# A change to a kernel

A Trainium2 kernel in raw Bass. Each change is traced through the code before it is run; then its result is given, and at the end why.

## The inputs

From the reference program:

~~~python
kernel_name = 'mk_adaln_d1_jaxref_r8_71baa8'
_drawn_inputs = setup_inputs
def setup_inputs(seed: int=0):
    np.random.seed(seed)
    _w = jnp.asarray
    def _L0_attn_setup():
        import jax, jax.numpy as jnp
        import numpy as np
        HIDDEN = 256
        KEY = 256
        EPS = 1e-05
        key = jax.random.key(seed)
        k1, k2, k3 = jax.random.split(key, 3)
        B, S = (4, 256)
        x = jax.random.normal(k1, (B, S, HIDDEN), dtype=jnp.float32)
        bq = 1.0 / np.sqrt(HIDDEN)
        qkv = jax.random.uniform(k2, (HIDDEN, KEY * 3), minval=-bq, maxval=bq, dtype=jnp.float32)
        bo = 1.0 / np.sqrt(KEY)
        o_proj = jax.random.uniform(k3, (KEY, HIDDEN), minval=-bo, maxval=bo, dtype=jnp.float32)
        gamma = jnp.ones((HIDDEN,), dtype=jnp.float32)
        beta = jnp.zeros((HIDDEN,), dtype=jnp.float32)
        return {'x': x, 'qkv': qkv, 'o_proj': o_proj, 'gamma': gamma, 'beta': beta}
    _L0_attn_in = _L0_attn_setup()
    def _L0_ffn_setup():
        import jax, jax.numpy as jnp
        import numpy as np
        TOP_K = 4
        key = jax.random.key(seed)
        ks = jax.random.split(key, 8)
        B, S, D, E, H, HS = (2, 256, 256, 16, 128, 512)
        scaled = lambda k, shape, fan: jax.random.normal(k, shape, jnp.float32) * fan ** (-0.5)
        return {'x': jax.random.normal(ks[0], (B, S, D), jnp.float32), 'w_router': scaled(ks[1], (D, E), D), 'we1': scaled(ks[2], (E, D, H), D), 'we3': scaled(ks[3], (E, D, H), D), 'we2': scaled(ks[4], (E, H, D), H), 'ws1': scaled(ks[5], (D, HS), D), 'ws3': scaled(ks[6], (D, HS), D), 'ws2': scaled(ks[7], (HS, D), HS)}
    _L0_ffn_in = _L0_ffn_setup()
    _L0_c = _w((lambda *s: np.random.randn(*s).astype(np.float32) * 0.05)(2, 256))
    _L0_wmod = _w((lambda *s: np.random.randn(*s).astype(np.float32) * 0.05)(256, 6 * 256) * 256 ** (-0.5))
    _d = {'L0_attn_x': _L0_attn_in['x'], 'L0_attn_qkv': _L0_attn_in['qkv'], 'L0_attn_o_proj': _L0_attn_in['o_proj'], 'L0_attn_gamma': _L0_attn_in['gamma'], 'L0_attn_beta': _L0_attn_in['beta'], 'L0_ffn_w_router': _L0_ffn_in['w_router'], 'L0_ffn_we1': _L0_ffn_in['we1'], 'L0_ffn_we3': _L0_ffn_in['we3'], 'L0_ffn_we2': _L0_ffn_in['we2'], 'L0_ffn_ws1': _L0_ffn_in['ws1'], 'L0_ffn_ws3': _L0_ffn_in['ws3'], 'L0_ffn_ws2': _L0_ffn_in['ws2'], 'L0_c': _L0_c, 'L0_wmod': _L0_wmod}
    _x0 = _d['L0_attn_x']
    _d['L0_attn_x'] = jax.random.normal(jax.random.fold_in(jax.random.key(seed), 1), (2, 1024, 256), dtype=_x0.dtype)
    del _x0
    return _d
def setup_inputs(seed=0):
    import zlib
    import numpy as np
    out = dict(_drawn_inputs(seed))
    spreads = {'L0_attn_gamma': (1.0, 0.6), 'L0_attn_beta': (0.0, 0.8)}
    factors = {'L0_attn_qkv': 5.127,
     'L0_attn_o_proj': 5.288,
     'L0_ffn_w_router': 3.585,
     'L0_ffn_we1': 3.366,
     'L0_ffn_we3': 3.273,
     'L0_ffn_we2': 3.227,
     'L0_ffn_ws1': 7.321,
     'L0_ffn_ws3': 6.899,
     'L0_ffn_ws2': 6.845}
    for name, (base, spread) in spreads.items():
        noise = np.random.default_rng([zlib.crc32(name.encode()), seed]).standard_normal(out[name].shape)
        drawn = base * np.exp(spread * noise) if base else spread * noise
        out[name] = jnp.asarray(drawn.astype(out[name].dtype))
    for name, factor in factors.items():
        out[name] = (out[name] * factor).astype(out[name].dtype)
    return out
~~~

## The kernel

This version passes the check below. Parts that the changes do not touch are left out, as marked.

~~~python
from contextlib import ExitStack
import concourse.bass as bass
from concourse import mybir
F32 = mybir.dt.float32
F32R = mybir.dt.float32r
I32 = mybir.dt.int32
U32 = mybir.dt.uint32
ALU = mybir.AluOpType
ACT = mybir.ActivationFunctionType
AX = mybir.AxisListType
PE_ENGINE, SP_ENGINE, DVE_ENGINE = mybir.EngineType.PE, mybir.EngineType.SP, mybir.EngineType.DVE
P = 128
D = 256
DC = D // P
B, S = 2, 1024
T = B * S
NT = S // P
TILES = B * NT
# ... lines 19 to 26 left out
BT = TB // P
# ... lines 28 to 37 left out
FIRST = -5
LAST = TILES
KEY_SLOTS = NT + 2
# ... lines 41 to 49 left out
LOAD_OF = {e: n for n, (first, end) in enumerate(LOADS) for e in range(first, end)}
# ... lines 51 to 64 left out
def slot_of(t):
    return t if t < KEY_SLOTS else t - KEY_SLOTS
def key_runs(first, end):
    runs = []
    for t in range(first, end):
        if runs and slot_of(t) == runs[-1][1] + runs[-1][2]:
            runs[-1][2] += 1
        else:
            runs.append([t - first, slot_of(t), 1])
    return runs
def units_of(t):
    row, i = divmod(t, NT)
    first = row * UNITS + (i if i < BT else BT + 2 * (i - BT))
    return [(first + n // BT, n, min(BT, i + 1 - n)) for n in range(0, i + 1, BT)]
UNITS = BT + 2 * (NT - BT)
PT_RING = 3
def tile_of_unit(u):
    row, v = divmod(u, UNITS)
    return row * NT + (v if v < BT else BT + (v - BT) // 2)
NG = TILES // BT
# ... lines 85 to 94 left out
POWERS = {}
for _group in (g for s in range(FIRST, LAST + 2) for g in norms_of(s)):
    _count = len(set(POWERS.values())) + 1
    for _norm in _group:
        POWERS[_norm] = _count
# ... lines 100 to 106 stand in the diff
    ctx = ExitStack()
    with ctx:
        def sem(name):
            return ctx.enter_context(nc.semaphore(name))
        ORIGIN = (nc.sbuf_base + 31) // 32 * 32
# ... lines 112 to 114 left out
        def at(name, where, shape, dt=F32):
# ... lines 116 to 134 left out
        xn = at("xn", A + 8192, [P, 2, D])
        xf = at("xf", A + 8704, [P, 2, DC, P])
# ... lines 137 to 172 left out
        xs_own = [at(f"xs_own{n}", where, [P, ROW]) for n, where in enumerate(
# ... lines 174 to 176 left out
        y_in = [at(f"y_in{k}", where, [P, TILES, D]) for k, where in enumerate(
# ... lines 178 to 180 left out
        ident = sb("ident", [P, P])
# ... lines 182 to 188 left out
        earlier = sb("earlier", [P, P])
# ... lines 190 to 193 left out
        h2f = sb("h2f", [P, 2, DC, P])
# ... lines 195 to 230 left out
        places = sb("places", [1, 2 * NTL + NTL], I32)
        assert ORIGIN + 4 * free[0] <= nc.sbuf_usable_end, (ORIGIN + 4 * free[0], nc.sbuf_usable_end)
        def r_part(at_, n):
            return rpool[:, at_:at_ + n]
        KS = KEY_SLOTS * P
# ... lines 236 to 243 stand in the diff
        pT_lo = r_part(12800, 1536).rearrange("p (u k) -> p u k", k=BANK)
        wqk_hi = r_part(14336, 512).rearrange("p (c d) -> p c d", c=DC)
# ... lines 246 to 259 stand in the diff
            return ps[:, 2 * (t % 2):2 * (t % 2) + 2, :].rearrange("p b n -> p (b n)")[:, 0:(t % NT + 1) * P]
        def pv_out(t):
            if t == TILES - 1:
                return ps[:, Y1, 0:D]
            return ps[:, 2 * (t % 2) + 1, 0:D]
        LG_AT, RANK_AT, COUNT_AT = D, D + 4 * E, D + 8 * E
        def pv_side(t, at_, n):
            bank = Y1 if t == TILES - 1 else 2 * (t % 2) + 1
# ... lines 268 to 284 left out
        s_wqk_hi, s_wqk_lo, s_wvo_hi, s_wvo_lo = (sem(n) for n in ("wqk_hi", "wqk_lo", "wvo_hi", "wvo_lo"))
        tl = {n: sem("t_" + n) for n in (
            "bn1", "stat1", "u", "h", "bn2", "stat2", "xlo", "negmax", "vqlo", "ptlo", "rinv", "x1", "bn3", "stat3",
            "hlo",
            "shift2", "shift3", "rmul", "resid", "z2", "h2row", "lg",
            "xT", "vq", "scores", "pT", "h2T", "pv",
            "xn", "xf", "xhi", "exp", "vqhi", "pthi", "h2f", "hhi")}
        s_veps, s_rstd = sem("variance_eps"), sem("inverse_std")
        s_q, s_qhi, s_qlo = (sem(n) for n in ("query_mm", "query_hi", "query_lo"))
        def inverted(eng, n, t):
            eng.wait_ge(s_rstd, POWERS[n, t])
        def done(eng, stage_, t):
            if t >= 0:
                eng.wait_ge(tl[stage_], t + 1)
        s_rt, s_shifted, s_rexp, s_lg_mm, s_rank_read = (sem(n) for n in (
            "router_chain", "shifted", "router_exp", "last_logits_mm", "rank_read"))
# ... lines 301 to 311 left out
        s_rxT, s_rxhi, s_rxlo, s_rgu, s_rsilu, s_rg, s_rgT, s_rghi, s_rglo, s_rdown, s_ry = (sem("r_" + n) for n in (
            "xT", "xhi", "xlo", "gate_up", "silu", "g", "gT", "ghi", "glo", "down", "y"))
# ... lines 314 to 318 left out
        def load_routed(eng, first, end, sem_):
            for c in range(DC):
                rows = slice(c * P, (c + 1) * P)
# ... lines 322 to 338 left out
        def _(sp):
            with nc.allow_non_contiguous_dma(reason="small column loads"):
                sp.dma_start(cols[:, 2:2 + B, :], c_in.rearrange("b (c p) -> p b c", p=P)).then_inc(s_ld_c, 16)
            def token_tile(t):
                done(sp, "resid", t - 4)
                sp.dma_start(x_in[:, t % 4, :], x_t[t // NT, t % NT]).then_inc(s_x[t % 4], 16)
# ... lines 345 to 433 left out
        def _(pool):
            nc.gpsimd.memset(eps[:], EPS).then_inc(s_eps, 1)
            nc.gpsimd.memset(ident[:], 1.0).then_inc(s_const, 1)
# ... lines 437 to 478 left out
            def mean_shift(n, t):
                j = place_of(n, t)
                inverted(pool, n, t)
                nc.gpsimd.tensor_scalar(shift[:, n - 1, t % 4:t % 4 + 1], mv[:, n - 1, j, 0:1],
                                        rstd[:, n - 1, j:j + 1], -1.0, ALU.mult, ALU.mult
                                        ).then_inc(tl[f"shift{n}"], 1)
            def residual(t):
                done(pool, "h", t)
                if t % NT == 0:
                    pool.wait_ge(s_ga, t // NT + 1)
                nc.gpsimd.tensor_tensor(x1[:, t, :], h[:, t % 2, :], mod_a[:, t // NT, 2 * D:3 * D], ALU.mult
                                        ).then_inc(tl["rmul"], 1)
                done(pool, "rmul", t)
                nc.gpsimd.tensor_tensor(x1[:, t, :], x1[:, t, :], x_in[:, t % 4, :], ALU.add
                                        ).then_inc(tl["resid"], 1)
# ... lines 494 to 536 left out
        def _(act):
# ... lines 538 to 542 left out
            def load_table(func):
                act.wait_ge(s_eps, 1)
                if tables[0]:
                    act.wait_ge(s_table, tables[0])
                nc.scalar.activation(table_out[:], eps[:], func).then_inc(s_table, 1)
                tables[0] += 1
# ... lines 549 to 551 left out
            nc.scalar.activation(silu_c[:], cols[:, 2:4, :], ACT.Silu).then_inc(s_siluc, 1)
# ... lines 553 to 556 left out
            nc.scalar.activation(ident_r[:], ident[:], ACT.Copy).then_inc(s_constr, 1)
            nc.scalar.activation(mask_r[:], mask_raw[:], ACT.Copy).then_inc(s_constr, 1)
            act.wait_ge(s_wt_mm, 1)
            nc.scalar.activation(wT_sb[:, 0, :, :], ps[:, 6, :].rearrange("p (k c) -> p k c", k=DC), ACT.Copy
                                 ).then_inc(s_wt_a, 1)
            act.wait_ge(s_wt_mm, 3)
            nc.scalar.activation(wT_sb[:, 2, :, :], ps[:, 5, :].rearrange("p (k c) -> p k c", k=DC), ACT.Copy
                                 ).then_inc(s_wt_a, 1)
            act.wait_ge(s_wqk_mm, 1)
            nc.scalar.activation(wqk_hi, ps[:, 6, :].rearrange("p (c d) -> p c d", c=DC), ACT.Copy,
                                 scale=D ** -0.5).then_inc(s_wqk_hi, 1)
            def wvo_copy():
                act.wait_ge(s_wvo_mm, 1)
                nc.scalar.activation(wT_sb[:, 2, :, :], ps[:, 7, :].rearrange("p (c d) -> p c d", c=DC), ACT.Copy
                                     ).then_inc(s_wvo_raw, 1)
            def wvo_split(b):
                act.wait_ge(s_wvf, b + 1)
                nc.scalar.activation(wvo_hi[:, b, :, :], wT_sb[:, b, :, :], ACT.Copy).then_inc(s_wvo_hi, 1)
            def gate_a_copy():
                act.wait_ge(s_ga_mm, 2)
                nc.scalar.activation(mod_a[:, 1, 2 * D:3 * D], ps[:, 3, 0:D], ACT.Copy).then_inc(s_ga_raw, 1)
            def gate_b_copy():
                act.wait_ge(s_gb_mm, 2)
                nc.scalar.activation(gate_b[:], ps[:, 5, :].rearrange("p (b d) -> p b d", b=B), ACT.Copy
                                     ).then_inc(s_gb_raw, 1)
            def split_shared(e):
                act.wait_ge(s_ld_s, 5 * 16)
                act.wait_ge(s_wvo_lo, B)
                nc.scalar.activation(w_hi_s[:, e, 0:W2], w_raw_s[:, e, 0:W2], ACT.Copy).then_inc(s_whi_s, 1)
            def split_routed(e):
                act.wait_ge(s_ld_w[LOAD_OF[e]], 5 * 16)
                done(act, "pv", TILES - 1)
                nc.scalar.activation(w_hi_r[:, e, :], w_raw_r[:, e, :], ACT.Copy).then_inc(s_whi_r, 1)
            def silu_step(n):
                bank, whole = unit(n)
                act.wait_ge(s_ab, n + 1)
                if n < 2:
                    done(act, "vq", TILES - 1)
                elif n != UNITS_FIRST:
                    act.wait_ge(s_y, before_unit(n) + 1)
                if n == UNITS_FIRST + 1:
                    act.wait_ge(s_shared, UNITS_FIRST // SH)
                nc.scalar.activation(whole, ps[:, bank, :], ACT.Silu).then_inc(s_silu, 1)
            def router_exp(g):
                act.wait_ge(s_shifted, g + 1)
                nc.scalar.activation(cw[:], cw[:], ACT.Exp).then_inc(s_rexp, 1)
            def norm2(t):
                j = place_of(3, t)
                done(act, "shift3", t)
                if t == TILES - 1:
                    act.wait_ge(s_regions, 16 * 5)
                nc.scalar.activation(hrow[:, t, 0:D], x1[:, t, :], ACT.Identity, scale=rstd[:, 2, j:j + 1],
                                     bias=shift[:, 2, t % 4:t % 4 + 1]).then_inc(tl["z2"], 1)
            def norm2_cols(t):
                done(act, "h2T", t)
                done(act, "hlo", t - 2)
                if t == 0:
                    act.wait_ge(s_cols, 1)
                for c in range(DC):
                    last = nc.scalar.activation(h2f[:, t % 2, c, :], ps[:, Y0, c * P:(c + 1) * P], ACT.Identity,
                                                scale=mod_cols[:, t // NT, 1, c:c + 1],
                                                bias=mod_cols[:, t // NT, 0, c:c + 1])
                last.then_inc(tl["h2f"], 1)
            def norm2_hi(t):
                b, j = divmod(t, BT)
                done(act, "h2f", t)
                nc.scalar.activation(h2T_hi[:, b, :, j * P:(j + 1) * P], h2f[:, t % 2, :, :], ACT.Copy
                                     ).then_inc(tl["hhi"], 1)
            def norm2_rows(t):
                done(act, "h2T", t + 1)
                nc.scalar.activation(hrow[:, t, 0:D], ps[:, Y0, D:2 * D], ACT.Copy).then_inc(tl["h2row"], 1)
            def norm1_rows(t):
                done(act, "shift2", t)
                done(act, "xT", t - 2)
# ... lines 631 to 665 stand in the diff
                    if t == 0:
                        act.wait_ge(s_ld_cols, 32)
                    done(act, "xlo", t - 2)
                    for c in range(DC):
                        last = nc.scalar.activation(xf[:, t % 2, c, :], ps[:, Y0, c * P:(c + 1) * P], ACT.Identity,
                                                    scale=cols[:, 0, c:c + 1], bias=cols[:, 1, c:c + 1])
                    last.then_inc(tl["xf"], 1)
                    done(act, "xf", t)
                    if t >= KEY_SLOTS:
# ... lines 675 to 680 stand in the diff
                    if t >= 2:
                        done(act, "pT", units_of(t - 2)[-1][0])
                    done(act, "rinv", t - 4)
                    nc.scalar.activation(probs[:, t % 2, 0:(t % NT + 1) * P], score_banks(t), ACT.Exp,
                                         bias=negmax[:, t % 4:t % 4 + 1],
# ... lines 686 to 704 stand in the diff
                    norm1_rows(s + 3)
                if s == -2:
                    wvo_split(0)
                    load_table(ACT.Exp)
                if s == 5:
                    wvo_split(1)
                if s - 1 in RANKED_AT and s < LAST:
                    router_exp(RANKED_AT.index(s - 1))
                if 12 <= s < 12 + SH:
                    split_shared(s - 12)
            norm2(TILES - 2)
            norm2_cols(TILES - 3)
            norm2_rows(TILES - 4)
            silu_step(1)
            norm2(TILES - 1)
            norm2_cols(TILES - 2)
            norm2_rows(TILES - 3)
            norm2_hi(TILES - 3)
            norm2_hi(TILES - 2)
            splits = {3: [0, 1], 4: [2, 3], 5: [4, 5], 6: [6, 7], 7: [8, 9], 8: [10, 11], 9: [12], 10: [13, 14], 11: [15]}
            for n in range(2, UNITS_FIRST):
                silu_step(n)
                if n == 2:
                    norm2_cols(TILES - 1)
                    norm2_rows(TILES - 2)
                    norm2_hi(TILES - 1)
                if n == 3:
                    norm2_rows(TILES - 1)
                if n == 2:
                    router_exp(NG - 1)
                    load_table(ACT.Silu)
                for e in splits.get(n, []):
                    split_routed(e)
            def x_hi(n):
                act.wait_ge(s_rxT, n + 1)
                nc.scalar.activation(xT_hi[:, n % 2].rearrange("p i c t -> p (i c t)"), ps[:, 6 + n % 2, :], ACT.Copy
                                     ).then_inc(s_rxhi, 1)
            def g_rows_hi(n):
                act.wait_ge(s_rgT, n + 1)
                nc.scalar.activation(gT_hi[:, n % 2].rearrange("p i t -> p (i t)"), ps[:, 2 + n % 2, 0:2 * P],
                                     ACT.Copy).then_inc(s_rghi, 1)
            def silu_rows(n):
                act.wait_ge(s_rgu, n + 1)
                nc.scalar.activation(r_silu[:, n % 2], ps[:, n % 2, :].rearrange("p (i w) -> p i w", i=2)[:, :, 0:H],
                                     ACT.Silu).then_inc(s_rsilu, 1)
            def y_rows(n):
# ... lines 751 to 754 left out
                nc.scalar.activation(y_sb[:, r].rearrange("p i d -> p (i d)"), ps[:, 4 + n % 2, :], ACT.Copy
                                     ).then_inc(s_ry, 1)
            silu_step(UNITS_FIRST)
# ... lines 758 to 769 left out
            for n in range(UNITS_FIRST + 1, UNITS_SH):
                silu_step(n)
        @block.vector
        def _(dve):
# ... lines 774 to 818 left out
            def wqk_split():
                dve.wait_ge(s_wqk_hi, 1)
                nc.vector.scalar_tensor_tensor(out=wqk_lo, in0=ps[:, 6, :].rearrange("p (c d) -> p c d", c=DC),
                                               scalar=D ** -0.5, in1=wqk_hi.bitcast(F32), op0=ALU.mult,
                                               op1=ALU.subtract).then_inc(s_wqk_lo, 1)
            def wvo_gate(b):
                dve.wait_ge(s_wvo_raw, 1)
                dve.wait_ge(s_ga, b + 1)
                for c in range(DC):
                    last = nc.vector.tensor_tensor(wT_sb[:, b, c, :], wT_sb[:, 2, c, :], mod_a[:, b, 2 * D:3 * D],
                                                   ALU.mult)
                last.then_inc(s_wvf, 1)
            def wvo_split(b):
                dve.wait_ge(s_wvo_hi, b + 1)
                nc.vector.tensor_tensor(wvo_lo[:, b, :, :], wT_sb[:, b, :, :], wvo_hi[:, b, :, :].bitcast(F32),
                                        ALU.subtract).then_inc(s_wvo_lo, 1)
# ... lines 835 to 845 left out
            def stats(n, src, t):
                done(dve, f"stat{n}", t - 4)
                nc.vector.bn_stats(bn[:, n - 1, place_of(n, t), :], src).then_inc(tl[f"bn{n}"], 1)
            def stats_end(n, t, read_by):
# ... lines 850 to 852 left out
                    inverted(dve, n, t - 4)
                nc.vector.bn_aggr(mv[:, n - 1, place_of(n, t), :], bn[:, n - 1, place_of(n, t), :]).then_inc(tl[f"stat{n}"], 1)
            def x_lo(t):
                at = slot_of(t) * P
                done(dve, "xhi", t)
# ... lines 858 to 874 stand in the diff
                tok = slice(j * P, (j + 1) * P)
                nc.vector.tensor_tensor(h2T_lo[:, b, :, tok], h2f[:, t % 2, :, :],
                                        h2T_hi[:, b, :, tok].bitcast(F32), ALU.subtract).then_inc(tl["hlo"], 1)
            chain = [0]
            def link(ins):
# ... lines 880 to 886 left out
            def logits(t):
                if t < TILES - 3:
                    done(dve, "pv", t + 3)
                    src = pv_side(t + 3, LG_AT, E)
                else:
                    dve.wait_ge(s_lg_mm, t - (TILES - 3) + 1)
                    src = ps[:, Y1, LG_AT + (t - (TILES - 4)) * E:LG_AT + (t - (TILES - 4) + 1) * E]
                nc.vector.tensor_copy(lg[:, t // BT % 2, t % BT, :], src).then_inc(tl["lg"], 1)
            def route_choose(g):
# ... lines 896 to 902 left out
                nc.vector.tensor_tensor(cw[:], mine, top8[:, :, 0:1].broadcast_to(full), ALU.subtract
# ... lines 904 to 927 left out
            def rank_read(g):
                dve.wait_ge(s_rank_mm, g + 1)
                if g < NG - 1:
                    done(dve, "pv", RANKED_AT[g])
                src = ps[:, Y1, RANK_AT:RANK_AT + BT * E] if g == NG - 1 else pv_side(RANKED_AT[g], RANK_AT, BT * E)
# ... lines 933 to 935 left out
            def route_slots(g):
                tiles = slice(g * BT, (g + 1) * BT)
                def end_of(m, i):
                    return m[:, tiles, D:ROW].rearrange("p t (e two) -> p t e two", two=2)[:, :, :, i]
# ... lines 940 to 961 left out
            def route_places():
                count, tiles_of, upto, from_, past, own, a1, a2 = (tb[:, n, :] for n in range(8))
                dve.wait_ge(s_rank_mm, NG)
                dve.wait_ge(s_slots, NG)
# ... lines 966 to 1001 left out
                nc.vector.tensor_tensor(tv[:, 8:9], tv[:, 3:4], tv[:, 4:5], ALU.subtract).then_inc(s_tv, 1)
# ... lines 1003 to 1028 left out
            def split_shared(e):
                dve.wait_ge(s_whi_s, e + 1)
                nc.vector.tensor_tensor(w_lo_s[:, e, 0:W2], w_raw_s[:, e, 0:W2], w_hi_s[:, e, 0:W2].bitcast(F32),
                                        ALU.subtract).then_inc(s_wlo_s, 1)
            def split_routed(e):
                dve.wait_ge(s_whi_r, e + 1)
                nc.vector.tensor_tensor(w_lo_r[:, e, :], w_raw_r[:, e, :], w_hi_r[:, e, :].bitcast(F32),
                                        ALU.subtract).then_inc(s_wlo_r, 1)
# ... lines 1037 to 1090 left out
            def residual_scaled(t):
                done(dve, "resid", t - 1)
                nc.vector.tensor_tensor(x1[:, t, :], h[:, t % 2, :], mod_a[:, t // NT, 2 * D:3 * D], ALU.mult
                                        ).then_inc(tl["rmul"], 1)
            def residual_added(t):
                done(dve, "rmul", t)
                nc.vector.tensor_tensor(x1[:, t, :], x1[:, t, :], x_in[:, t % 4, :], ALU.add
                                        ).then_inc(tl["resid"], 1)
# ... lines 1099 to 1101 left out
            def norm1_centred(c):
                done(dve, "stat1", c)
                done(dve, "resid", c - 2)
                done(dve, "xn", c - 2)
                if c % NT == 0:
                    dve.wait_ge(s_mod1, 2 * (c // NT + 1))
                nc.vector.scalar_tensor_tensor(out=h[:, c % 2, :], in0=x_in[:, c % 4, :],
                                               scalar=mv[:, 0, c % 4, 0:1], in1=mod_a[:, c // NT, D:2 * D],
                                               op0=ALU.subtract, op1=ALU.mult).then_inc(tl["u"], 1)
            def norm1_scaled(c):
                inverted(dve, 1, c)
                done(dve, "u", c)
                nc.vector.scalar_tensor_tensor(out=h[:, c % 2, :], in0=h[:, c % 2, :],
                                               scalar=rstd[:, 0, c % 4:c % 4 + 1], in1=mod_a[:, c // NT, 0:D],
                                               op0=ALU.mult, op1=ALU.add).then_inc(tl["h"], 1)
# ... lines 1117 to 1137 left out
            x_lo(0)
# ... lines 1139 to 1142 left out
            x_lo(1)
# ... lines 1144 to 1148 left out
            norm1_centred(3)
            stats1(4)
            norm1_scaled(3)
            stats_end(1, 4, "u")
            stats2(3)
# ... lines 1154 to 1159 stand in the diff
                        done(dve, "pthi", u)
                        nc.vector.tensor_tensor(pT_lo[:, u % PT_RING, 0:n * P], ps[:, X0 + u % 2, 0:n * P],
                                                pT_hi[:, u % PT_RING, 0:n * P].bitcast(F32), ALU.subtract
                                                ).then_inc(tl["ptlo"], 1)
                t = s
                if 0 <= t < TILES:
                    done(dve, "scores", t)
                    done(dve, "exp", t - 4)
                    nc.vector.tensor_reduce(negmax[:, t % 4:t % 4 + 1], score_banks(t), AX.X, ALU.max,
                                            negate=True).then_inc(tl["negmax"], 1)
                if s == LAST:
                    g_step(0)
                a, c = s + 5, s + 4
                if a < TILES:
                    stats1(a)
                if c < TILES:
# ... lines 1176 to 1182 stand in the diff
                t = s - 1
                if 0 <= t < TILES:
                    done(dve, "exp", t)
                    done(dve, "x1", t - 4)
                    nc.vector.reciprocal(rinv[:, t % 4:t % 4 + 1], rowsum[:, t % 4:t % 4 + 1]
                                         ).then_inc(tl["rinv"], 1)
# ... lines 1189 to 1193 left out
                if 0 <= t < TILES:
# ... lines 1195 to 1200 left out
                    done(dve, "pv", t)
                    nc.vector.scalar_tensor_tensor(out=x1[:, t, :], in0=pv_out(t),
                                                   scalar=rinv[:, t % 4:t % 4 + 1], in1=x1[:, t, :],
                                                   op0=ALU.mult, op1=ALU.add).then_inc(tl["x1"], 1)
# ... lines 1205 to 1242 left out
            route_choose(NG - 1)
            route_count(NG - 1)
            g_step(3)
            rank_read(NG - 1)
            route_slots(NG - 1)
            norm2_lo(TILES - 1)
            splits = {4: [0, 1, 2], 5: [3, 4], 6: [5, 6], 7: [7, 8, 9], 8: [10, 11], 9: [12], 10: [13, 14], 11: [15]}
            for n in range(SH, UNITS_FIRST):
# ... lines 1251 to 1259 left out
                for e in splits.get(n, []):
# ... lines 1261 to 1331 left out
        def _(pe):
            def split3(dst, w, x_, first, last):
                nc.tensor.matmul(dst, w[0], x_[0], start=first, stop=False)
                nc.tensor.matmul(dst, w[0], x_[1], start=False, stop=False)
                return nc.tensor.matmul(dst, w[1], x_[0], start=False, stop=last)
# ... lines 1337 to 1390 left out
            def transpose_back(t):
                if t < TILES:
                    done(pe, "z2", t)
                    done(pe, "xf", min(t + 5, TILES - 1))
                done(pe, "h2f", t - 1)
                done(pe, "h2row", t - 2)
                if t < TILES:
                    for c in range(DC):
                        last = nc.tensor.transpose(ps[:, Y0, c * P:(c + 1) * P], hrow[:, t, c * P:(c + 1) * P],
                                                   ident[:])
                if t > 0:
                    for c in range(DC):
                        last = nc.tensor.transpose(ps[:, Y0, D + c * P:D + (c + 1) * P], h2f[:, (t - 1) % 2, c, :],
                                                   ident[:])
                last.then_inc(tl["h2T"], 1)
            def logits(t, to):
                done(pe, "h2f", t)
                if t == 0:
                    pe.wait_ge(s_ld_wr, 16)
                for c in range(DC):
                    last = nc.tensor.matmul(to, h2f[:, t % 2, c, :], wr[:, c, :], start=(c == 0), stop=(c == DC - 1))
# ... lines 1412 to 1425 left out
            def tile_places():
                pe.wait_ge(s_carry, NG)
                nc.tensor.matmul(ps[:, Y1, COUNT_AT:COUNT_AT + E], ones[:], carry[:, NG % 2, :], start=True, stop=True)
            def tile_values():
                pe.wait_ge(s_tv, 1)
                for n, what in enumerate((5, 7, 6, 8, 2)):
                    last = nc.tensor.matmul(ps[:, Y0, n * NTL:(n + 1) * NTL], tv[:, what:what + 1].broadcast_to((P, P)),
                                            ident[:, 0:NTL], start=True, stop=True)
                last.then_inc(s_places_mm, 1)
            def gate_up(n):
# ... lines 1436 to 1439 left out
                elif n == 1:
                    done(pe, "exp", TILES - 1)
                first = unit(n)[0]
                for bank, to in ((first, w1_at), (first + 1, w3_at)):
                    if n == 0 and to is w3_at:
                        done(pe, "x1", TILES - 2)
                    for c in range(DC):
                        cols_ = slice(to(c), to(c) + H)
                        last = split3(ps[:, bank, :], (w_hi_s[:, e, cols_], w_lo_s[:, e, cols_]),
                                      (h2T_hi[:, b, c, :], h2T_lo[:, b, c, :]), c == 0, c == DC - 1)
                last.then_inc(s_ab, 1)
            def down(n, tiles=range(BT)):
                b, e = divmod(n, SH)
                pe.wait_ge(s_g, n + 1)
                for j in tiles:
# ... lines 1455 to 1457 left out
                    tok = slice(j * P, (j + 1) * P)
                    last = nc.tensor.matmul(to, unit(n)[1][:, tok], w_raw_s[:, e, W2:WX],
                                            start=(e == 0 and b < NB - 1 and j % 2 == 0), stop=(e == SH - 1),
                                            skip_group_check=True)
                if BT - 1 in tiles or n == UNITS_SH - 1:
                    last.then_inc(s_y, 1)
            def place_sum(k, first):
                pe.wait_ge(s_yin[max(k, 1) - 1][NB - 1], 32 if k < 2 else 16)
                for j in range(BT):
# ... lines 1467 to 1472 stand in the diff
                    gate_a()
                if s == 0:
                    gate_b(0)
                    gate_b(1)
                t = s - 1
                if 0 <= t < TILES:
# ... lines 1479 to 1481 left out
                        pe.wait_ge(s_gb_raw, 1)
                    done(pe, "exp", t)
                    for u, first, n in units_of(t):
                        done(pe, "ptlo", u - 2)
                        for j in range(n):
# ... lines 1487 to 1498 stand in the diff
                        pe.wait_ge(s_mod1, 2)
                    if t == 1:
                        pe.wait_ge(s_ga, 1)
                    row0, i = t // NT * NT, t % NT
                    for first in range(0, i + 1, BT):
                        end = min(first + BT, i + 1)
                        dst = ps[:, 2 * (t % 2) + first // BT, :]
                        own = end == i + 1
                        if first > 0:
                            done(pe, "x1", t - 2)
                        for off, slot, n in key_runs(row0 + first, row0 + end):
                            masked = own and first + off + n == end
# ... lines 1511 to 1539 stand in the diff
                        pe.wait_ge(s_wvo_lo, t // NT + 1)
                    tok = slice(slot_of(t) * P, (slot_of(t) + 1) * P)
                    def values(bank):
                        for c in range(DC):
                            last = split3(ps[:, bank, 0:D], (xnT_hi[:, c, tok], xnT_lo[:, c, tok]),
                                          (wvo_hi[:, t // NT, c, :], wvo_lo[:, t // NT, c, :]), c == 0, c == DC - 1)
                        return last
                    def queries():
                        for m in range(DC):
                            for c in range(DC):
                                last = split3(ps[:, Y1, D + m * P:D + (m + 1) * P],
                                              (wqk_hi[:, c, m * P:(m + 1) * P], wqk_lo[:, c, m * P:(m + 1) * P]),
                                              (xnT_hi[:, c, tok], xnT_lo[:, c, tok]), c == 0, c == DC - 1)
                        return last
                    if t in QUERY_FIRST:
# ... lines 1555 to 1558 left out
                        values(QUERY_FIRST[t]).then_inc(tl["vq"], 1)
                    else:
                        values(Y1)
                        queries().then_inc(tl["vq"], 1)
                if s == LAST:
# ... lines 1564 to 1566 left out
                if 0 <= t < TILES:
                    done(pe, "x1", t - 2)
                    if t == 0:
                        pe.wait_ge(s_mod1, 4)
                    if t == 1:
                        pe.wait_ge(s_ga_raw, 1)
                    if t in RANKED_AT:
# ... lines 1574 to 1579 stand in the diff
                        for j in range(n):
                            slot = slot_of(row0 + first + j)
                            last = split3(pv_out(t),
                                          [m[:, u % PT_RING, j * P:(j + 1) * P] for m in (pT_hi, pT_lo)],
                                          [m[:, slot, :] for m in (v_hi, v_lo)],
                                          first + j == 0, first + j == i)
                    last.then_inc(tl["pv"], 1)
                if 0 <= s - 3 and s < LAST:
                    transpose_back(s - 3)
                if s == LAST - 1:
                    done(pe, "exp", TILES - 2)
                    gate_up(0)
            def last_logits(t):
                done(pe, "x1", TILES - 1)
                done(pe, "lg", t - 1)
                logits(t, ps[:, Y1, LG_AT + (t - (TILES - 4)) * E:LG_AT + (t - (TILES - 4) + 1) * E]
# ... lines 1596 to 1599 left out
            for n in range(2, UNITS_FIRST):
# ... lines 1601 to 1608 left out
                if n == 4:
                    done(pe, "lg", TILES - 1)
                    tile_places()
                    rank(NG - 1, ps[:, Y1, RANK_AT:RANK_AT + BT * E])
                if n == 7:
                    done(pe, "h2row", TILES - 1)
# ... lines 1615 to 1627 left out
            def rows_back(n):
# ... lines 1629 to 1631 left out
                for i in tiles_of(n):
                    for c in range(DC):
                        last = nc.tensor.transpose(ps[:, 6 + n % 2, (i * DC + c) * P:(i * DC + c + 1) * P],
                                                   rows_of(n)[i][:, c * P:(c + 1) * P], ident[:])
                last.then_inc(s_rxT, 1)
            def rows_gate_up(n, of):
# ... lines 1638 to 1643 left out
                for i in tiles_of(n):
                    for c in range(DC):
                        last = split3(ps[:, n % 2, i * D:(i + 1) * D],
# ... lines 1647 to 1650 left out
            def g_back(n):
# ... lines 1652 to 1654 left out
                for i in tiles_of(n):
                    last = nc.tensor.transpose(ps[:, 2 + n % 2, i * P:(i + 1) * P], r_g[:, n % 2, i, :], ident[:])
# ... lines 1657 to 1721 left out
~~~

## The check

Each version is built for the chip and then run in the instruction-level simulator with its race detector on. The run must end, and the outputs must be finite and agree with the reference within bounds. A version can fail by a data race, a semaphore race, a deadlock, NaN or inf, wrong values, a read of memory that it has not written, or a refusal by the build. The simulator fills memory that was never written with NaN and refuses most reads of bytes that still belong to an earlier tile.

## Change 1, to the kernel above

~~~diff
--- before.py
+++ after.py
@@ -100,7 +100,9 @@
 def place_of(n, t):
     return (t + n - 1) % 4
 UNITS_FIRST = 12
+EARLY = 3
 QUERY_FIRST = {1: 3, 2: 3, 3: 1}
+SINGLE = 4
 def adaln_block(nc, x, qkv, o_proj, gamma, beta, w_router, we1, we3, we2, ws1, ws3, ws2, c_in, wmod, out):
     xg = nc.dram_tensor("xg_rows", (XG_ROWS, ROW), F32, kind="Internal").ap()
     yb = nc.dram_tensor("y_rows", (Y_ROWS, D), F32, kind="Internal").ap()
@@ -236,8 +238,8 @@
         V_HI, Q_HI, V_LO, Q_LO = 0, KEY_SLOTS * D, KEY_SLOTS * D + 2 * D, 2 * KEY_SLOTS * D + 2 * D
         v_hi = r_part(V_HI, KEY_SLOTS * D).rearrange("p (t d) -> p t d", d=D)
         v_lo = r_part(V_LO, KEY_SLOTS * D).rearrange("p (t d) -> p t d", d=D)
-        qT_hi = r_part(Q_HI, 2 * D).rearrange("p (s c t) -> p s c t", s=2, c=DC)
-        qT_lo = r_part(Q_LO, 2 * D).rearrange("p (s c t) -> p s c t", s=2, c=DC)
+        qT_hi = r_part(Q_HI, 2 * D).rearrange("p (c s t) -> p c s t", s=2, c=DC)
+        qT_lo = r_part(Q_LO, 2 * D).rearrange("p (c s t) -> p c s t", s=2, c=DC)
         xnT_hi = r_part(6144, DC * KS).rearrange("p (c t) -> p c t", c=DC)
         xnT_lo = r_part(8704, DC * KS).rearrange("p (c t) -> p c t", c=DC)
         pT_hi = r_part(11264, 1536).rearrange("p (u k) -> p u k", k=BANK)
@@ -246,14 +248,17 @@
         wqk_lo = r_part(14848, 512).rearrange("p (c d) -> p c d", c=DC)
         wvo_hi = r_part(15360, 1024).rearrange("p (b c d) -> p b c d", b=B, c=DC)
         wvo_lo = r_part(16384, 1024).rearrange("p (b c d) -> p b c d", b=B, c=DC)
-        def vq(v0, q0, t):
-            at = v0 + slot_of(t) * D
-            apart = q0 + t % 2 * D - at
-            return r_part(at, 2 * apart).rearrange("p (two x) -> p two x", two=2)[:, :, 0:D]
+        def pair_of(v0, q0, n):
+            return r_part(q0, 2 * D) if n % 2 == 0 else r_part(v0 + slot_of(n - 1) * D, 2 * D)
+        def keys_at(n):
+            at = slot_of(n) * P
+            return slice(at, at + 2 * P)
         def v_of(v0, t):
             return r_part(v0 + slot_of(t) * D, D)
         def q_of(q0, t):
-            return r_part(q0 + t % 2 * D, D)
+            return r_part(q0, 2 * D).rearrange("p (c s t) -> p c s t", s=2, c=DC)[:, :, t % 2, :]
+        def y1_queries():
+            return ps[:, Y1, D:2 * D].rearrange("p (c t) -> p c t", c=DC)
         ps = ctx.enter_context(nc.psum_tensor("ps", [P, 8, BANK], F32))
         X0, Y0, Y1, TR = 4, 6, 7, 6
         def score_banks(t):
@@ -631,35 +636,7 @@
                 nc.scalar.activation(xn[:, t % 2, :], h[:, t % 2, :], ACT.Identity,
                                      scale=rstd[:, 1, place_of(2, t):place_of(2, t) + 1], bias=shift[:, 1, t % 4:t % 4 + 1]
                                      ).then_inc(tl["xn"], 1)
-            for s in range(FIRST, LAST + 1):
-                if s == -2:
-                    wvo_copy()
-                if s == 1:
-                    gate_b_copy()
-                if 0 <= s - 4:
-                    norm2_cols(s - 4)
-                if s == LAST:
-                    norm2(s - 3)
-                    norm2_rows(s - 5)
-                t = s - 1
-                if 0 <= t < TILES:
-                    for u, first, n in units_of(t):
-                        done(act, "pT", u)
-                        if u >= PT_RING:
-                            done(act, "pv", tile_of_unit(u - PT_RING))
-                        nc.scalar.activation(pT_hi[:, u % PT_RING, 0:n * P], ps[:, X0 + u % 2, 0:n * P],
-                                             ACT.Copy).then_inc(tl["pthi"], 1)
-                if s == LAST:
-                    router_exp(NG - 2)
-                    load_table(ACT.Silu)
-                    silu_step(0)
-                if 0 <= s - 5 and s < LAST:
-                    norm2_rows(s - 5)
-                if 0 <= s - 3 and s < LAST:
-                    norm2(s - 3)
-                if 0 <= s - 4:
-                    norm2_hi(s - 4)
-                t = s + 2
+            def columns(t):
                 if 0 <= t < TILES:
                     at = slot_of(t) * P
                     done(act, "xT", t)
@@ -675,6 +652,38 @@
                         done(act, "scores", NT - 1)
                     nc.scalar.activation(xnT_hi[:, :, at:at + P], xf[:, t % 2, :, :], ACT.Copy
                                          ).then_inc(tl["xhi"], 1)
+            for s in range(FIRST, LAST + 1):
+                if s == -2:
+                    wvo_copy()
+                if s == 1:
+                    gate_b_copy()
+                if 0 <= s - 4:
+                    norm2_cols(s - 4)
+                if s == LAST:
+                    norm2(s - 3)
+                    norm2_rows(s - 5)
+                if 0 <= s - 5 and s < LAST:
+                    norm2_rows(s - 5)
+                if EARLY <= s:
+                    columns(s + 2)
+                t = s - 1
+                if 0 <= t < TILES:
+                    for u, first, n in units_of(t):
+                        done(act, "pT", u)
+                        if u >= PT_RING:
+                            done(act, "pv", tile_of_unit(u - PT_RING))
+                        nc.scalar.activation(pT_hi[:, u % PT_RING, 0:n * P], ps[:, X0 + u % 2, 0:n * P],
+                                             ACT.Copy).then_inc(tl["pthi"], 1)
+                if s == LAST:
+                    router_exp(NG - 2)
+                    load_table(ACT.Silu)
+                    silu_step(0)
+                if 0 <= s - 3 and s < LAST:
+                    norm2(s - 3)
+                if 0 <= s - 4:
+                    norm2_hi(s - 4)
+                if s < EARLY:
+                    columns(s + 2)
                 t = s
                 if 0 <= t < TILES:
                     done(act, "negmax", t)
@@ -686,19 +695,22 @@
                                          accum_out=rowsum[:, t % 4:t % 4 + 1]).then_inc(tl["exp"], 1)
                 t = s + 1
                 if 0 <= t < TILES:
-                    if t in QUERY_FIRST:
+                    if t == 0:
+                        done(act, "vq", 0)
+                        nc.scalar.activation(q_of(Q_HI, 0), y1_queries(), ACT.Copy).then_inc(s_qhi, 1)
+                        nc.scalar.activation(v_of(V_HI, 0), ps[:, Y1, 0:D], ACT.Copy).then_inc(tl["vqhi"], 1)
+                    elif t < SINGLE:
                         act.wait_ge(s_q, t)
                         done(act, "scores", t - 2)
-                        nc.scalar.activation(q_of(Q_HI, t), ps[:, Y1, D:2 * D], ACT.Copy).then_inc(s_qhi, 1)
-                    done(act, "vq", t)
-                    done(act, "scores", t - 2)
-                    if t >= KEY_SLOTS:
-                        done(act, "pv", NT - 1)
-                    if t in QUERY_FIRST:
+                        nc.scalar.activation(q_of(Q_HI, t), y1_queries(), ACT.Copy).then_inc(s_qhi, 1)
+                        done(act, "vq", t)
                         nc.scalar.activation(v_of(V_HI, t), ps[:, QUERY_FIRST[t], 0:D], ACT.Copy).then_inc(tl["vqhi"], 1)
                     else:
-                        nc.scalar.activation(vq(V_HI, Q_HI, t), ps[:, Y1, :].rearrange("p (two x) -> p two x", two=2),
-                                             ACT.Copy).then_inc(tl["vqhi"], 1)
+                        done(act, "vq", t)
+                        done(act, "scores", t - 1)
+                        if t > KEY_SLOTS:
+                            done(act, "pv", NT - 1)
+                        nc.scalar.activation(pair_of(V_HI, Q_HI, t), ps[:, Y1, :], ACT.Copy).then_inc(tl["vqhi"], 1)
                 if s == -1:
                     gate_a_copy()
                 if 0 <= s + 3 < TILES:
@@ -858,17 +870,20 @@
                 nc.vector.tensor_tensor(xnT_lo[:, :, at:at + P], xf[:, t % 2, :, :],
                                         xnT_hi[:, :, at:at + P].bitcast(F32), ALU.subtract).then_inc(tl["xlo"], 1)
             def vq_lo(t):
-                if t in QUERY_FIRST:
-                    dve.wait_ge(s_qhi, t)
-                    nc.vector.tensor_tensor(q_of(Q_LO, t), ps[:, Y1, D:2 * D], q_of(Q_HI, t).bitcast(F32),
+                if t < SINGLE:
+                    if t == 0:
+                        done(dve, "vqhi", 0)
+                    else:
+                        dve.wait_ge(s_qhi, t + 1)
+                    nc.vector.tensor_tensor(q_of(Q_LO, t), y1_queries(), q_of(Q_HI, t).bitcast(F32),
                                             ALU.subtract).then_inc(s_qlo, 1)
                     done(dve, "vqhi", t)
-                    nc.vector.tensor_tensor(v_of(V_LO, t), ps[:, QUERY_FIRST[t], 0:D], v_of(V_HI, t).bitcast(F32),
-                                            ALU.subtract).then_inc(tl["vqlo"], 1)
+                    nc.vector.tensor_tensor(v_of(V_LO, t), ps[:, QUERY_FIRST.get(t, Y1), 0:D],
+                                            v_of(V_HI, t).bitcast(F32), ALU.subtract).then_inc(tl["vqlo"], 1)
                     return
                 done(dve, "vqhi", t)
-                nc.vector.tensor_tensor(vq(V_LO, Q_LO, t), ps[:, Y1, :].rearrange("p (two x) -> p two x", two=2),
-                                        vq(V_HI, Q_HI, t).bitcast(F32), ALU.subtract).then_inc(tl["vqlo"], 1)
+                nc.vector.tensor_tensor(pair_of(V_LO, Q_LO, t), ps[:, Y1, :], pair_of(V_HI, Q_HI, t).bitcast(F32),
+                                        ALU.subtract).then_inc(tl["vqlo"], 1)
             def norm2_lo(t):
                 b, j = divmod(t, BT)
                 done(dve, "hhi", t)
@@ -1154,6 +1169,8 @@
             stats_end(2, 3, "shift2")
             modulation2()
             for s in range(0, LAST + 1):
+                if EARLY <= s and s + 2 < TILES:
+                    x_lo(s + 2)
                 t = s - 1
                 if 0 <= t < TILES:
                     for u, first, n in units_of(t):
@@ -1176,7 +1193,7 @@
                     norm1_centred(c)
                 if a < TILES:
                     stats_end(1, a, "u")
-                if s + 2 < TILES:
+                if s < EARLY:
                     x_lo(s + 2)
                 if c < TILES:
                     norm1_scaled(c)
@@ -1467,6 +1484,37 @@
                     nc.tensor.matmul(ps[:, 4 + j // 2, j % 2 * D:(j % 2 + 1) * D], ident[:],
                                      y_in[k][:, (NB - 1) * BT + j, :], start=(first and j % 2 == 0), stop=False,
                                      skip_group_check=True)
+            def columns(t):
+                if 0 <= t < TILES:
+                    done(pe, "xn", t)
+                    done(pe, "xf", t - 1)
+                    done(pe, "h2f", t - 6)
+                    done(pe, "h2row", t - 7)
+                    if t == 0:
+                        pe.wait_ge(s_wqk_lo, 1)
+                    for c in range(DC):
+                        last = nc.tensor.transpose(ps[:, Y0, c * P:(c + 1) * P], xn[:, t % 2, c * P:(c + 1) * P],
+                                                   ident[:])
+                    last.then_inc(tl["xT"], 1)
+            def queries_of_two(n):
+                done(pe, "xlo", n + 1)
+                done(pe, "vqlo", n - 1)
+                for m in range(DC):
+                    for c in range(DC):
+                        last = split3(ps[:, Y1, m * D:(m + 1) * D],
+                                      (wqk_hi[:, c, m * P:(m + 1) * P], wqk_lo[:, c, m * P:(m + 1) * P]),
+                                      (xnT_hi[:, c, keys_at(n)], xnT_lo[:, c, keys_at(n)]), c == 0, c == DC - 1)
+                last.then_inc(tl["vq"], 1)
+            def values_of_two(n):
+                done(pe, "vqlo", n - 1)
+                if (n - 1) % NT == 0:
+                    pe.wait_ge(s_wvo_lo, n // NT + 1)
+                for i, t in enumerate((n - 1, n)):
+                    tok = slice(slot_of(t) * P, (slot_of(t) + 1) * P)
+                    for c in range(DC):
+                        last = split3(ps[:, Y1, i * D:(i + 1) * D], (xnT_hi[:, c, tok], xnT_lo[:, c, tok]),
+                                      (wvo_hi[:, t // NT, c, :], wvo_lo[:, t // NT, c, :]), c == 0, c == DC - 1)
+                last.then_inc(tl["vq"], 1)
             for s in range(FIRST, LAST + 1):
                 if s == -1:
                     modulation1()
@@ -1487,12 +1535,14 @@
                             last = nc.tensor.transpose(ps[:, X0 + u % 2, j * P:(j + 1) * P],
                                                        probs[:, t % 2, (first + j) * P:(first + j + 1) * P], ident[:])
                         last.then_inc(tl["pT"], 1)
+                if EARLY <= s:
+                    columns(s + 2)
                 t = s
                 if 0 <= t < TILES:
-                    if t in QUERY_FIRST:
-                        pe.wait_ge(s_qlo, t)
+                    if t < SINGLE:
+                        pe.wait_ge(s_qlo, t + 1)
                     else:
-                        done(pe, "vqlo", t)
+                        done(pe, "vqlo", t - t % 2)
                     done(pe, "exp", t - 2)
                     if t == 0:
                         pe.wait_ge(s_constr, 2)
@@ -1511,29 +1561,24 @@
                             keys = slice(slot * P, (slot + n) * P)
                             for c in range(DC):
                                 last = split3(dst[:, off * P:(off + n) * P],
-                                              (qT_hi[:, t % 2, c, :], qT_lo[:, t % 2, c, :]),
+                                              (qT_hi[:, c, t % 2, :], qT_lo[:, c, t % 2, :]),
                                               (xnT_hi[:, c, keys], xnT_lo[:, c, keys]), c == 0,
                                               c == DC - 1 and not masked)
                         if own:
                             last = nc.tensor.matmul(dst[:, (i - first) * P:(i - first + 1) * P], ident_r[:],
                                                     mask_r[:], start=False, stop=True)
                     last.then_inc(tl["scores"], 1)
-                t = s + 2
-                if 0 <= t < TILES:
-                    done(pe, "xn", t)
-                    done(pe, "xf", t - 1)
-                    done(pe, "h2f", t - 6)
-                    done(pe, "h2row", t - 7)
-                    if t == 0:
-                        pe.wait_ge(s_wqk_lo, 1)
-                    for c in range(DC):
-                        last = nc.tensor.transpose(ps[:, Y0, c * P:(c + 1) * P], xn[:, t % 2, c * P:(c + 1) * P],
-                                                   ident[:])
-                    last.then_inc(tl["xT"], 1)
+                if s < EARLY:
+                    columns(s + 2)
                 if s == -1:
                     modulation2()
                 t = s + 1
-                if 0 <= t < TILES:
+                if SINGLE <= t < TILES:
+                    if t % 2 == 0:
+                        queries_of_two(t)
+                    else:
+                        values_of_two(t)
+                if 0 <= t < SINGLE:
                     done(pe, "xlo", t)
                     done(pe, "vqlo", t - 1)
                     if t % NT == 0:
@@ -1574,6 +1619,8 @@
                         rank(RANKED_AT.index(t), pv_side(t, RANK_AT, BT * E))
                     if t >= 3:
                         logits(t - 3, pv_side(t, LG_AT, E))
+                    if t >= SINGLE:
+                        done(pe, "vqlo", t - t % 2 + 1)
                     row0, i = t // NT * NT, t % NT
                     for u, first, n in units_of(t):
                         done(pe, "ptlo", u)
~~~

### Trace

**Step 1, hunks in order.**
- Constants: `EARLY = 3` and `SINGLE = 4`.
- `qT_hi`/`qT_lo` go from (s c t) to (c s t). `vq` is replaced by `pair_of` and `keys_at`, `q_of` becomes strided, and `y1_queries` views bank 7.
- ACT: the xf/xhi work moves into `columns`, which runs before the pthi copies when s >= 3. `norm2_rows(s-5)` also moves earlier. The query/value copies are single for t < 4 and paired after; `s_qhi` gains an increment at t = 0.
- DVE: `vq_lo` follows the same split and `s_qlo` gains an increment. `x_lo(s+2)` goes to the head of the step for s >= 3.
- PE: adds `columns`, `queries_of_two` and `values_of_two`. The waits before scores change, qT indexing is swapped, and pv gains a vqlo wait.

**Step 2, extents.** KEY_SLOTS = 10, so Q_HI = 2560..3072, V_LO = 3072..5632 and Q_LO = 5632..6144; xnT_hi starts at 6144. For even n, `pair_of` is exactly the 512 query words. For odd n it begins at slot_of(n-1)*256. n = 5 gives slots 4,5; n = 9 gives slots 8,9, ending at 2560; n = 11 gives slots 0,1; n = 15 gives slots 4,5. An even first tile never straddles the wrap at 10. `keys_at(8)` is 1024..1280 and `keys_at(10)` is 0..256. All are in bounds.

**Step 3, does the layout agree?** `queries_of_two` writes `ps[:, Y1, m*D:(m+1)*D]` with 256 tokens, so the bank holds (c, s, token). The flat copy gives qT in (c s t). Scores read `qT_hi[:, c, t % 2, :]`; the even tile is s = 0. Single tiles copy [P,2,128] from `y1_queries()` into `q_of`, also (c, token). For odd n the bank holds V(n-1), V(n), which matches adjacent slots. The two start flags in bank 7 belong to successive finished groups, so clearing the bank's bits loses nothing. Each output is within one bank. The values are right.

**Step 4, semaphore counts.** `vq` and `vqlo` still rise once per t. `s_qhi` after t = 0,1,2,3 is 1,2,3,4, and DVE waits `t + 1` for t >= 1. `s_qlo` is likewise 1..4, and PE waits `t + 1`. PE's `s_q` increment for t = 1..3 is in omitted lines; the ACT wait `s_q >= t` is unchanged. At t = 0 DVE waits vqhi(0), issued by ACT after the query copy; the Trainium skill's PSUM page calls the ScalarE queue strict FIFO. That wait also keeps ACT's and DVE's reads of bank 7 apart, a collision the same page warns of. For t = 1..3 ACT then reads bank 3, 3 or 1 while DVE reads bank 7.

**Step 5, are queries overwritten early?** The pair copy at n = 4 replaces the queries of tiles 2 and 3. ACT waits `done(act, "scores", t - 1)`, hence scores(3). PE issues those at s = 3 before `queries_of_two(4)`, so the wait can be met. DVE writes Q_LO after vqhi, inheriting that order. Scores(4) and scores(5) both wait vqlo(4). The next overwrite, n = 6, waits scores(5).

**Step 6, are values present before pv?** pv follows the transposes of t = s-1. pv(4) at s = 5 waits vqlo(5), produced for step 4; pv(5) also waits vqlo(5); pv(15) waits vqlo(15). Singles: PE waits vqlo(0..2) at t = 1..3 and vqlo(3) in `queries_of_two(4)` at s = 3, before pv(3) at s = 4. Old row values are first overwritten at n = 11, where `t > KEY_SLOTS` brings the pv(7) wait; n = 10 writes queries only, so the strict comparison is enough.

**Step 7, key columns.** Queries(4) read keys 4 and 5. `done(pe, "xlo", n + 1)` waits xlo(5), and `columns(5)` comes early in the same PE step s = 3. Values(5) use the same keys. Later pairs repeat with n+1 = s+2. Slot 0 is overwritten by tile 10 at s = 8, after ACT's wait for scores(7). wvo: n = 9 waits `s_wvo_lo >= 2` before either row-1 tile is computed.

**Step 8, can the early columns close a cycle?** At step s PE first transposes probabilities. It needs exp(s-1) and ptlo(u-2). With at most two units per tile, both u-2 values belong to tile s-2 or earlier, handled in step s-1. `columns(s+2)` needs xn(s+2) and xf(s+1) from step s-1, h2f(s-4), and h2row(s-5). ACT produces the last two at the head of step s from h2T(s-4), which PE gives in step s-1. ACT then needs xT(s+2), and DVE at its head needs xhi(s+2). Neither chain passes through this step's pthi or ptlo. At s = 3 the h2 waits vanish; at s = 10 tile 12 uses h2f(6) and h2row(5); s = 13 gives the last tile, 15. s = 14 and 15 are guarded. For s = 0..2 the old order remains. No cycle appears.

**Step 9, bank 6.** `columns(s+2)` writes Y0 after the readers of `transpose_back(s-4)` are done: h2f(s-4) covers its first half and h2row(s-5) its second. `transpose_back(s-3)` then waits xf(s+2) through `min(t + 5, TILES - 1)`. The earlier `norm2_rows` still waits for h2T(s-4) and so cannot write hrow under the transpose.

**Step 10, bank 7 at the end.** For t = 15, `logits(12, pv_side(...))` writes Y1 columns from 256, yet the new `done(pe, "vqlo", 15)` comes after it. Scores(15) now waits only vqlo(14). Could DVE still be reading V(15)? PE has earlier waited exp(15) at s = 16. ACT issues exp(15) after vqhi(15), and exp waits negmax(15). The call of `vq_lo` is in omitted lines; if it keeps the per-step position its operands imply (tile s+1 in step s), vqlo(15) precedes negmax(15) on DVE. The write is then ordered. At s = 15, `gate_up(0)` puts its w3 half behind x1(14), the reader of bank 1, which suggests banks 0 and 1 rather than 7; `unit` is not printed.

**Step 11, banks 1 and 3 for singles.** V(3) sits in bank 1 and pv(2) writes that bank at s = 3; `queries_of_two(4)` has waited vqlo(3) first. V(2) in bank 3 precedes pv(1) at s = 2, where t = 3 waits vqlo(2). Scores(0) dropping its vqlo(0) wait is harmless: it reads only queries and keys, with `s_qlo >= 1`.

**Step 12, weighing.** No printed path yields a fault. The riskiest new access is the logits write into Y1 at t = 15 ahead of its vqlo wait, closed by `done(pe, "exp", t)` through negmax(15), given the unseen `vq_lo` position. The remaining risk is in omitted waits on the changed counters. The forecast is a pass.

Verdict before the run: it passes the check (chance of passing: 86 in 100).

### Result

The version passed the check.

## Why change 1 passed

A near version failed with a data race:

~~~text
PsumBankConflict: PSUM bank conflict (core 0): DVE READ(ps) and the earlier Activation READ(ps) both use PSUM bank 7, partitions 0-31, and nothing orders them: the earlier instruction is Activation instruction #24 and engine DVE is only synchronized with Activation instructions through #23.
Prior Instruction I-1881 : ACT Activation out=[dt.float32r@rpool_67_set:[[17408, 128], [1, 256]]] in=[dt.float32@ps_set+3584:[[4096, 128], [1, 256]], 0, 1, 0] func=ActivationFunctionType.Copy  update:S[t_vqhi]++1
[cut]
~~~

From that version to this one:

~~~diff
--- before.py
+++ after.py
@@ -872,5 +872,8 @@
             def vq_lo(t):
                 if t < SINGLE:
-                    dve.wait_ge(s_qhi, t + 1)
+                    if t == 0:
+                        done(dve, "vqhi", 0)
+                    else:
+                        dve.wait_ge(s_qhi, t + 1)
                     nc.vector.tensor_tensor(q_of(Q_LO, t), y1_queries(), q_of(Q_HI, t).bitcast(F32),
                                             ALU.subtract).then_inc(s_qlo, 1)
~~~

The near version broke at tile 0. Its queries and values both sit in bank 7, and ACT makes two copies from it: `q_of(Q_HI, 0)` with `s_qhi`, then `v_of(V_HI, 0)` with `tl["vqhi"]`. DVE's first subtraction also reads bank 7 through `y1_queries()`.

The near version started it after `dve.wait_ge(s_qhi, t + 1)`, value 1, which only the query copy satisfies. The message matches. I-1881 reads `ps_set+3584`, which is 7*512 and so column 0 of bank 7; it is 256 wide and updates `t_vqhi`, so it is the value copy, instruction #24. DVE was synchronized through #23, likely the query copy. The message does not print the DVE instruction; it is likely the query subtraction.

`done(dve, "vqhi", 0)` waits for the value copy itself. The query copy precedes it on ACT, whose queue the PSUM page calls strict FIFO, so both ACT reads are ordered before DVE's.

Tiles 1 to 3 keep the `s_qhi` wait because `QUERY_FIRST` puts their values in bank 3, 3 or 1. Pairs use one ACT copy and wait for its `vqhi`.

The rule is in the message and on the PSUM page: two engines on one bank and quadrant must be ordered, reads against reads included.

The trace in hindsight. The forecast was right. Step 4 decided it: it names the `vqhi(0)` wait and ties it to the bank 7 reads of ACT and DVE, exactly the near version's fault. Step 11 is false in "it reads only queries and keys": scores(0) also reads `ident_r` and `mask_r` for the mask, covered by `pe.wait_ge(s_constr, 2)`; its conclusion about values stands. Step 10 rested on the unseen position of the `vq_lo` call and, for `gate_up(0)`, on the unprinted `unit`. Step 4 left the `s_q` increment to omitted lines. The pass settles these doubts for the checker only: no race, deadlock or wrong value was found with those lines in place. The chip was not run.

To carry over. When one engine copies two parts of a PSUM bank and another engine then reads that bank, check that the wait covers the last copy, even if the reader needs only the first part's result.
